# A change to a kernel

A Trainium2 kernel in raw Bass. Each change is traced through the code before it is run; then its result is given, and at the end why.

## The inputs

The reference program's inputs, by name, type and shape:

~~~text
x: float32 [8, 128, 128]
ctx_1024: float32 [8, 128, 128]
mask_BxS2_ff0: float32 [8, 128]
L0_attn_gate_w: float32 [128, 1, 7]
L0_attn_gate_b: float32 [128]
L0_attn_cand_w: float32 [128, 1, 7]
L0_attn_cand_b: float32 [128]
L0_attn_log_decay: float32 [128]
L0_attn_out_w: float32 [128, 128]
L0_attn_out_b: float32 [128]
L0_attn_norm_w: float32 [128]
L0_xattn_Wq: float32 [128, 128]
L0_xattn_bq: float32 [128]
L0_xattn_Wk: float32 [128, 128]
L0_xattn_bk: float32 [128]
L0_xattn_Wv: float32 [128, 128]
L0_xattn_bv: float32 [128]
L0_xattn_Wp: float32 [128, 128]
L0_xattn_bp: float32 [128]
L0_ffn_router_gate: float32 [8, 128]
L0_ffn_w_gate: float32 [8, 512, 128]
L0_ffn_router_up: float32 [8, 128]
L0_ffn_w_up: float32 [8, 512, 128]
L0_ffn_router_down: float32 [8, 512]
L0_ffn_w_down: float32 [8, 128, 512]
~~~

## The kernel

This version passes the check below. Parts that the changes do not touch are left out, as marked.

~~~python
from contextlib import ExitStack
import concourse.bass as bass
from concourse import mybir
F32 = mybir.dt.float32
F32R = mybir.dt.float32r
BF16 = mybir.dt.bfloat16
U32 = mybir.dt.uint32
ALU = mybir.AluOpType
ACT = mybir.ActivationFunctionType
AX_X = mybir.AxisListType.X
P = 128
B = 8
HB = 4
TP = 2
W2 = TP * P
TAPS = 7
PAD = TAPS // 2
ROW = P + 2 * PAD
HEADS, DH = 16, 8
NG = 4
NS = 4
E = 8
I = 512
IC = I // P
SCALE = float(DH) ** -0.5
RMS_EPS = 1.1920929e-07
LN_EPS = 1e-05
WCH = 1024
NCH = 3 * E * I // WCH
WBUF = 3
CPW = E * I // WCH
CAUSAL = -3.3895313892515355e38
C_GW, C_CW, C_GB, C_CB, C_LD = 0, TAPS, 2 * TAPS, 2 * TAPS + 1, 2 * TAPS + 2
C_QLOW = C_LD + 1
C_KLOW = C_QLOW + 1
C_AS = C_KLOW + 1
C_AW = C_AS + 1
C_AM = C_AW + 1
C_BK, C_BQ = C_AM + 1, C_AM + 2
NCOL = C_BQ + 1
NAT = 512
BATCH = [range(0, 2), range(2, 4), range(4, 8)]
BY_PE = 2
A_ROWS = 5
A_K, A_Q, A_T = 0, NG * P, 2 * NG * P
A_COLS = 2 * NG * P + W2
M_COLS = B * P
R_OB, R_NW, R_BV, R_BP, R_HM, R_IO = 0, P, 2 * P, 3 * P, 4 * P, 4 * P + NS * P
NROW = R_IO + E
COPIES = 4
MASK_HI, MASK_LO, MAX_HI, MAX_LO = range(COPIES - 1, 4 * COPIES, COPIES)
EARLY = {'PE': [('WM', 9), ('GC', 0), ('GC', 1), ('O', 0), ('C1', 0), ('KN', 0), ('K', 0), ('X1', 0), ('C1', 1), ('V', 0), ('KN', 1), ('Q', 0), ('V', 1), ('C1', 2), ('S', 0, 0), ('O', 1), ('S', 0, 1), ('C1', 3), ('C1', 4), ('A', 0), ('X1', 1), ('ST', 0, 0), ('ST', 0, 1), ('C1', 5), ('C1', 6), ('PV', 0, 0), ('C1', 7), ('PV', 0, 1), ('WO', 0), ('S', 1, 0), ('C1', 8), ('C1', 9), ('X2', 0), ('QN', 0), ('LG', 0), ('C1', 10), ('C1', 11), ('C1', 12), ('C1', 13), ('S', 1, 1), ('T', 0), ('T', 1), ('A', 1)], 'ACT': [('AX',), ('GT', 0), ('O', 0), ('KE', 0), ('X1', 0), ('KN', 0), ('W', 0), ('GT', 1), ('QE', 0), ('W', 1), ('KN', 1), ('O', 1), ('X1', 1), ('W', 2), ('W', 3), ('ST', 0, 0), ('ST', 0, 1), ('DC',), ('W', 4), ('W', 6), ('X2', 0), ('LG', 0), ('QN', 0), ('W', 5), ('T', 0), ('T', 1), ('W', 7)], 'DVE': [('GC', 0), ('AX',), ('GT', 0), ('GC', 1, 0), ('GC', 1, 1), ('O', 0), ('GC', 1, 2), ('QW',), ('GC', 1, 3), ('N1', 0), ('N1A', 0), ('GC', 1, 4), ('GC', 1, 5), ('GC', 1, 6), ('N1B', 0), ('KE', 0), ('KN', 0), ('GT', 1), ('V', 0), ('MX',), ('QE', 0), ('KN', 1), ('WL', 1, 0), ('O', 1), ('S', 0, 0), ('S', 0, 1), ('N1', 1), ('N1A', 1), ('V', 1), ('NM', 0), ('A', 0), ('N1B', 1), ('WL', 1, 1), ('RD',), ('WL', 3, 1), ('WL', 3, 0), ('PV', 0, 1), ('WO', 0), ('N2', 0), ('S', 1, 0), ('LG', 0), ('WL', 5, 1), ('T', 0), ('QN', 0), ('S', 1, 1), ('NM', 1), ('A', 1), ('T', 1)], 'POOL': [('GT', 0), ('N1', 0), ('N1B', 0), ('WL', 0, 0), ('GT', 1), ('WL', 0, 1), ('VM', 0), ('N1', 1), ('N1B', 1), ('WL', 2, 1), ('X1', 0), ('WL', 2, 0), ('ST', 0, 0), ('X1', 1), ('ST', 0, 1), ('WL', 4, 1), ('N2', 0), ('WL', 6, 0), ('WL', 6, 1), ('WL', 4, 0), ('XE', 0), ('XE', 1), ('XE', 2), ('WL', 5, 0), ('XE', 3), ('WL', 7, 1), ('VM', 1), ('WL', 7, 0)], 'SP': [('KN', 0), ('W', 0), ('MX',), ('MS',), ('W', 1), ('W', 3), ('W', 2), ('KN', 1), ('W', 4), ('QN', 0), ('W', 5), ('W', 6)]}
LATE = {'ACT': [(5.0, ('W', 11)), (1.5, ('W', 10)), (2.0, ('W', 9)), (2.0, ('W', 8))], 'DVE': [(2.0, ('WL', 8, 0)), (2.0, ('WL', 8, 1)), (5.5, ('WL', 11, 0)), (3.5, ('WL', 9, 1)), (9.0, ('WL', 10, 0)), (2.0, ('WL', 9, 0)), (3.0, ('WL', 10, 1)), (7.0, ('WL', 11, 1))], 'POOL': [], 'SP': [(-3.5, ('W', 7)), (9.5, ('W', 8))]}
TURNED = 2
TILE_AT = [1.0, 3.0, 2.0, 5.0, 10.0, 10, 10.5, 13.0, 13.0, 14.0, 17.0, 16.5, 17.5, 18.5, 24.0]
SCALED_AT = [23.0, 28.5, 33.0, 35.0, 35.0, 36.5, 38.0, 41.5, 44.0]
PAIR_AT = [8.5, 9.0]
SPAN = {1: (-2.5, 6.5), 2: (7.0, 23.5)}
BRANCH_AT = [-3.5, 7.5, 11.0, 13.0, 15.5, 16.9, 19.0]
def tile_plan(t):
    nxt = t + 1
    steps = [("A", t), ("VM", nxt), ("ST", t, 0), ("ST", t, 1), ("PV", t, 0), ("PV", t, 1), ("S", nxt, 0), ("WO", t),
             ("S", nxt, 1), ("N2", t), ("NM", nxt), ("X2", t), ("LG", t)]
    steps = [(at, step) for at, step in zip(TILE_AT, steps) if step[1] < B]
    if t < TURNED:
        steps += list(zip(TILE_AT[-2:], [("XE", 4 * t), ("XE", 4 * t + 1)]))
    else:
        scaled = [(what, 4 * t + k) for what in ("XE", "T") for k in range(4)]
        steps += list(zip(SCALED_AT, [("CG", t)] + scaled))
    if t % TP == TP - 1 and nxt < B:
# ... lines 71 to 107 left out
def schedule(engine):
    per_tile = 3 * E
    attention = []
    for t in range(1, B):
        start, end = SPAN.get(t, (per_tile * (t - 2), per_tile * (t - 1)))
        attention += [(start + (end - start) * at / per_tile, step) for at, step in tile_plan(t)]
    attention += list(zip(BRANCH_AT, [("GT", 2), ("O", 2), ("N1", 2), ("N1A", 2), ("N1B", 2), ("X1", 2), ("QN", 1)]))
    attention.sort(key=lambda x: x[0])
    plan = list(EARLY[engine])
    early = [step for steps in EARLY.values() for step in steps]
    attention = [x for x in attention if x[1] not in early] + LATE.get(engine, [])
    attention.sort(key=lambda x: x[0])
    now = 0
    for t in range(B + 1):
        for step in expert_plan(t):
            if step[0] in "GUD":
                while attention and attention[0][0] <= now:
                    plan.append(attention.pop(0)[1])
                now += 1
            plan.append(step)
            if step[0] == "T" and step[1] < 4 * TURNED and step[1] % 4 < 2:
                plan.append(("XE", step[1] + 2))
    return plan
def decoder_layer(nc, x_tok, x_t, ctx_t, cols, rows, aux, out_w, w_q, w_k, w_v, w_p, w_kn, w_qn,
                  r_gu, r_down, w_gate, w_up, w_down, out):
    with ExitStack() as ctx:
        def sb(name, shape, dt=F32):
            return ctx.enter_context(nc.sbuf_tensor(name, shape, dt))
        def sem(name):
            return ctx.enter_context(nc.semaphore(name))
        XT = sb("XT", [P, B, ROW])
        X = sb("X", [P, B, P])
        CT = sb("CT", [P, B * P])
        AUX = sb("AUX", [P, A_COLS], F32R)
        CO = sb("CO", [P, NCOL])
        RO = sb("RO", [P, NROW])
        OW = sb("OW", [P, P])
        WQ = sb("WQ", [P, NG, P])
        WK = sb("WK", [P, NG, P])
        WV = sb("WV", [P, P])
        WKN = sb("WKN", [P, P])
        WQN = sb("WQN", [P, P])
        BQS = sb("BQS", [P, 1])
        WP = sb("WP", [P, P])
        RGU = sb("RGU", [P, 2 * E])
        RD = sb("RD", [P, IC * E])
        RDH = sb("RDH", [P, IC * E], F32R)
        RDL = sb("RDL", [P, IC * E], F32R)
        ID = sb("ID", [P, P])
        IDB = sb("IDB", [P, P], BF16)
        CM = sb("CM", [P, P], BF16)
        DIAG = sb("DIAG", [P, TAPS, P])
        DEC = sb("DEC", [P, 1])
        HGB = sb("HGB", [P, 1])
        MHALF = sb("MHALF", [P, HB])
        WH = sb("WH", [P, 3, E * I], F32R)
        WL = sb("WL", [P, 3, E * I], F32R)
        CAND = sb("CAND", [P, HB * P])
        GATE = sb("GATE", [P, HB * P])
        Y = sb("Y", [P, B, P])
        MS = sb("MS", [P, B])
        RS = sb("RS", [P, B])
        ST6 = sb("ST6", [P, HB, 6])
        MV = sb("MV", [P, B, 2])
        RSTD = sb("RSTD", [P, B])
        X1T = sb("X1T", [P, B * P])
        LOW = sb("LOW", [P, NG * W2], F32R)
        HIGH_LOW = LOW[:, :].rearrange("p (j t) -> p j t", j=2)
        QS = sb("QS", [P, NG, W2], F32R)
        KS = sb("KS", [P, NG, W2], F32R)
        QSA = sb("QSA", [P, NG, P], F32R)
        VB = CT[:, :].rearrange("p (t d) -> p t d", t=B)
        VM = sb("VM", [P, 2, NS, P])
        NM = sb("NM", [P, NS, NG])
        NMS = sb("NMS", [P, NG, P])
        PT = sb("PT", [P, NS, NG, P])
        RC = sb("RC", [P, P])
        OT = sb("OT", [P, P])
        ZST = sb("ZST", [P, 6])
        ZMV = sb("ZMV", [P, 2])
        ZR = sb("ZR", [P, 1])
        X2T = sb("X2T", [P, P])
        LG = sb("LG", [P, 2, E])
        V8 = sb("V8", [P, 2, 8])
        I8 = sb("I8", [P, 2, 8], U32)
        IF = sb("IF", [P, 2, 2])
        DV = sb("DV", [P, 2])
        EX = sb("EX", [P, 2])
        SM = sb("SM", [P, 2])
        P0 = sb("P0", [P, 2])
        P1 = sb("P1", [P, 2])
        OH = sb("OH", [P, 2, E])
        CGU = sb("CGU", [P, B, 2, E])
        XH = sb("XH", [P, 2, E * P], F32R)
        XL = sb("XL", [P, 2, E * P], F32R)
        ITH = sb("ITH", [P, I], F32R)
        ITL = sb("ITL", [P, I], F32R)
        LT = sb("LT", [E, P])
        DLG = sb("DLG", [P, E])
        DV8 = sb("DV8", [P, 8])
        DI8 = sb("DI8", [P, 8], U32)
        DIF = sb("DIF", [P, 2])
        DD = sb("DD", [P, 1])
        DE = sb("DE", [P, 1])
        DS = sb("DS", [P, 1])
        DP = sb("DP", [P, 2])
        DC = sb("DC", [P, 2, E])
        CD = sb("CD", [P, E])
# ... lines 216 to 218 left out
        CGT = CAND[0:2 * E, 0:P]
        KD = nc.dram_tensor("KD", (P, COPIES, B * P), F32, kind="Internal").ap()
        QD = nc.dram_tensor("QD", (P, COPIES, B * P), F32, kind="Internal").ap()
        MD = nc.dram_tensor("MD", (2 + DH, B * P), F32, kind="Internal").ap()
        CGD = nc.dram_tensor("CGD", (B, 2 * E * P), F32, kind="Internal").ap()
        ROOM = sb("ROOM", [P, WBUF * WCH])
        RAW = ROOM[:, :].rearrange("p (s c) -> p s c", s=WBUF)
        XE = XT[:, :, :].rearrange("p b r -> p (b r)")[:, 0:1024].rearrange("p (s e t) -> p s e t", s=2, e=4)
        CB = ROOM[:, 0:2048].rearrange("p (r e t) -> p r e t", r=2, e=E)
        TH = DIAG[:, 0:IC, :].rearrange("p a b -> p (a b)")
        YD = ROOM[:, 2560:2816].rearrange("p (s t) -> p s t", s=2)
        OUT = ROOM[:, 2816:3072].rearrange("p (s t) -> p s t", s=2)
        INT = GATE
        PS = ctx.enter_context(nc.psum_tensor("PS", [P, 8, 512], F32))
        B_GC, B_CC, B_O = [0, 2, 3], 2, [1, 4, 4]
        PAIRS, LATER = [5, 0], 5
        FIRST_JOBS = 7
        ONE = 7
        TURN, LOGIT = 0, 4
        AUX_RAW = PT[0:A_ROWS, :, :, :].rearrange("p a b c -> p (a b c)")
        AUX_LOW = XH[0:A_ROWS, :, :].rearrange("p a b -> p (a b)")
        MASKS = XL[0:A_ROWS, 0, :]
# ... lines 241 to 248 left out
        c_id = sem("c_id")
        c_dg = sem("c_dg")
        c_dve = sem("c_dve")
        c_act = sem("c_act")
        c_dgc = sem("c_dgc")
        c_aux = sem("c_aux")
        dv = sem("dv")
        pl = sem("pl")
        w_hi = [sem("w_hi0"), sem("w_hi1"), sem("w_hi2")]
        w_lo = [sem("w_lo0"), sem("w_lo1"), sem("w_lo2")]
        pe_gc = sem("pe_gc")
        pe_cc = sem("pe_cc")
        pe_p = sem("pe_p")
        pe_n = sem("pe_n")
        pe_v = sem("pe_v")
        pe_o = sem("pe_o")
        pe_x1 = sem("pe_x1")
        pe_s = sem("pe_s")
        pe_aug = sem("pe_aug")
# ... lines 268 to 343 left out
        NLK, NLT, NLQ = 4 * 16, 4 * 16, 3 * 16
        def flat(ap):
            return ap.rearrange("p a b -> p (a b)")
        def product_bank(t, which):
            return 1 + (4 * t + which) % 3
        def turn_bank(k):
            return LOGIT if k in (1, 3) else TURN
        def down_bank(t, half):
            return product_bank(t + 1, 2 + half if t + 1 < B else half)
        def inner(t):
            return (ITH[:, :], ITL[:, :]) if t + 1 < B else (XH[:, 0, 0:I], XL[:, 0, 0:I])
        def tokens_of(j):
            return slice(BATCH[j][0] * P, (BATCH[j][-1] + 1) * P)
        def part_of(j):
            return tokens_of(j) if j < BY_PE else slice(0, HB * P)
        def batch_of(t):
            return next(j for j, tiles in enumerate(BATCH) if t in tiles)
        def tile_of_pair(t):
            return slice(t % TP * P, (t % TP + 1) * P)
# ... lines 363 to 365 left out
        def natural_bank(*job):
            return pair_bank(*job) if job in jobs else LOGIT
        def natural_tokens(what, n):
            return (n * NAT, NAT) if what == "KN" else ((W2, W2), (2 * W2, NAT))[n]
        def pair_bank(*job):
            n = jobs.index(job)
            return PAIRS[n % 2] if n < FIRST_JOBS else LATER
        def job_before(*job):
            n = jobs.index(job)
            same = [j for j in jobs[:n] if pair_bank(*j) == pair_bank(*job)]
            return same[-1] if same else None
        logit_jobs = [x for x in plan if x in (("KN", 0), ("KN", 1), ("QN", 0), ("T", 1), ("T", 3), ("O", 1), ("O", 2),
                                               ("L", 0))]
        w_src = [w_gate, w_up, w_down]
        def chunk(c):
            return c // CPW, (c % CPW) * WCH
        def chunks_in(b, n):
            return len(range(b, n, WBUF))
        @block.sync
        def _(sp):
# ... lines 386 to 394 left out
            sp.dma_start(XT[:, HB:B, PAD:PAD + P], x_t[:, HB:B, :]).then_inc(ld_x[2], 16)
            for c in range(WBUF):
                w, o = chunk(c)
                sp.dma_start(RAW[:, c, :], w_src[w][:, o:o + WCH]).then_inc(ld_w[c], 16)
            for x in schedule("SP"):
                what, args = x[0], x[1:]
                if what == "W" and args[0] + WBUF < NCH:
                    c = args[0] + WBUF
                    w, o = chunk(c)
                    sp.wait_ge(w_lo[c % WBUF], 2 * (c // WBUF))
                    sp.dma_start(RAW[:, c % WBUF, :], w_src[w][:, o:o + WCH]).then_inc(ld_w[c % WBUF], 16)
                elif what == "MX":
                    sp.wait_ge(c_aux, 5)
                    sp.dma_start(MD[0:2], MASKS[3:5, :].bitcast(F32)).then_inc(st_m, 16)
                    sp.dma_start(MD[2:4], MASKS[0:2, :].bitcast(F32)).then_inc(st_m, 16)
                    sp.dma_start(MD[4:2 + DH], AUX[32:32 + DH - 2, 0:M_COLS].bitcast(F32)).then_inc(st_m, 16)
                elif what == "MS":
                    sp.wait_ge(st_m, 48)
                    for dst, first in ((KD, 0), (QD, 2)):
                        sp.dma_start(dst[:, COPIES - 1, :].rearrange("(h d) t -> h d t", d=DH),
                                     MD[None, first:first + DH, :].broadcast_to([HEADS, DH, B * P])).then_inc(st_s, 16)
                elif what in ("KN", "QN"):
                    n, = args
                    first, count = natural_tokens(what, n)
                    sp.wait_ge(d_nat, naturals.index(x) + 1)
                    for j in range(3):
                        low = j == (2 if what == "KN" else 1)
                        sp.dma_start((KD if what == "KN" else QD)[:, j, first:first + count],
                                     HIGH_LOW[:, int(low), 0:count].bitcast(F32)).then_inc(st_n, 16)
                elif what == "KL":
                    u, = args
                    tokens = slice(u * W2, (u + 1) * W2)
                    sp.wait_ge(st_s, 32)
                    sp.wait_ge(st_n, 48 * (naturals.index(("KN", u // 2)) + 1))
                    sp.wait_ge(pe_st, 2 * TP * u)
                    sp.dma_start(KS[:, :, :].bitcast(F32),
                                 KD[:, :, tokens].rearrange("(g p) j t -> (p j) g t", g=NG)).then_inc(ld_ks, 16)
                elif what == "QL":
                    u, = args
                    tokens = slice(u * W2, (u + 1) * W2)
                    sp.wait_ge(st_n, 48 * (naturals.index(("QN", u // 2)) + 1))
                    sp.wait_ge(pe_s, 2 * TP * u)
                    sp.wait_ge(d_qsa, TP * u)
                    sp.dma_start(QS[:, :, :].bitcast(F32),
                                 QD[:, :, tokens].rearrange("(g p) j t -> (p j) g t", g=NG)).then_inc(ld_qs, 16)
                elif what == "CG":
                    t, = args
                    sp.wait_ge(a_cg, t - TURNED + 1)
                    sp.dma_start(CGD[t].rearrange("(e t) -> e t", t=P), CGT).then_inc(cg_st, 16)
                    if t == TURNED:
                        for split in w_lo:
                            sp.wait_ge(split, 2 * NCH // WBUF)
                        sp.wait_ge(f_t, 4 * TURNED)
                    sp.wait_ge(cg_st, 16 * (t - TURNED + 1))
                    for r in range(2):
                        sp.wait_ge(f_l, 4 * t - 2 + 2 * r)
                        sp.dma_start(CB[:, r, :, :].rearrange("p e t -> p (e t)"),
                                     CGD[t, r * E * P:(r + 1) * E * P].partition_broadcast(P)).then_inc(ld_cb[r], 16)
                elif what == "F":
                    t, = args
                    sp.wait_ge(f_out, t + 1)
# ... lines 456 to 459 left out
        def _(pool):
            g = nc.gpsimd
            steps = [0]
            def step(ins):
                steps[0] += 1
                ins.then_inc(pl, 1)
                return steps[0]
# ... lines 467 to 469 left out
            n = step(g.memset(CM[:, :], 0.0))
            pool.wait_ge(pl, n)
            g.affine_select(out=ID[:, :], in_=ID[:, :], compare_op=ALU.not_equal, fill=1.0, base=0,
                            pattern=[[-1, P]], channel_multiplier=1).then_inc(c_id, 1)
            g.affine_select(out=CM[:, :], in_=CM[:, :], compare_op=ALU.is_ge, fill=CAUSAL, base=0,
                            pattern=[[-1, P]], channel_multiplier=1).then_inc(c_id, 1)
            pool.wait_ge(c_id, 2)
            g.tensor_copy(IDB[:, :], ID[:, :]).then_inc(c_id, 1)
            g.memset(NMS[:, :, :], 0.0)
            g.memset(MHALF[:, :], -0.5).then_inc(c_id, 1)
            g.memset(AUX[:, :].bitcast(F32), 0.0).then_inc(c_id, 1)
            pool.wait_ge(c_id, 6)
            def inv_sqrt(dst, src, scale, eps, n):
                pool.wait_ge(pl, step(g.tensor_scalar(dst, src, scale, eps, ALU.mult, ALU.add)))
                return g.tensor_tensor(dst, dst, MHALF[:, 0:n], ALU.pow)
            pool.wait_ge(ld_r, 16)
            pool.wait_ge(ld_t, NLT)
            for x in schedule("POOL"):
                what, args = x[0], x[1:]
                if what == "GT":
                    j, = args
                    tiles = BATCH[j]
                    some = slice(tiles[0], tiles[-1] + 1)
                    g.tensor_tensor(Y[:, some, :], X[:, some, :],
                                    RO[:, None, R_OB:R_OB + P].broadcast_to([P, len(tiles), P]), ALU.add)\
                        .then_inc(p_xb, 1)
                elif what == "WL":
                    c, h = args
                    w, o = chunk(c)
                    o += h * WCH // 2
                    pool.wait_ge(w_hi[c % WBUF], c // WBUF + 1)
                    g.tensor_tensor(WL[:, w, o:o + WCH // 2], RAW[:, c % WBUF, h * WCH // 2:(h + 1) * WCH // 2],
                                    WH[:, w, o:o + WCH // 2].bitcast(F32), ALU.subtract)\
                        .then_inc(w_lo[c % WBUF], 1)
                elif what == "N1":
                    j, = args
                    tiles = BATCH[j]
                    some = slice(tiles[0], tiles[-1] + 1)
                    pool.wait_ge(a_ms, tiles[-1] + 1)
                    inv_sqrt(RS[:, some], MS[:, some], 1.0 / P, RMS_EPS, len(tiles)).then_inc(p_rs, 1)
                elif what == "N1B":
                    j, = args
                    tiles = BATCH[j]
                    some = slice(tiles[0], tiles[-1] + 1)
                    pool.wait_ge(d_mv, j + 1)
                    inv_sqrt(RSTD[:, some], MV[:, some, 1], 1.0, LN_EPS, len(tiles)).then_inc(p_r1, 1)
                elif what == "X1":
                    j, = args
                    tiles = BATCH[j]
                    pool.wait_ge(pe_x1, j + 1)
                    some = Y[:, tiles[0]:tiles[-1] + 1, :]
                    g.tensor_tensor(some, some, RO[:, None, R_BP:R_BP + P].broadcast_to([P, len(tiles), P]), ALU.add)\
                        .then_inc(p_x1b, 1)
                elif what == "VM":
                    t, = args
                    pool.wait_ge(d_vb, t // HB + 1)
                    if t >= 2:
                        pool.wait_ge(pe_pv, 2 * (t - 1))
                    g.tensor_tensor(VM[:, t % 2, :, :], VB[:, t, None, :].broadcast_to([P, NS, P]),
                                    RO[:, R_HM:R_HM + NS * P].rearrange("p (s d) -> p s d", s=NS),
                                    ALU.mult).then_inc(p_vm, 1)
                elif what == "ST":
                    t, p = args
                    pool.wait_ge(a_exp, 2 * t + p + 1)
                    v = PT[:, 2 * p:2 * p + 2, :, :].rearrange("k s g q -> k (s g) q")
                    g.affine_select(out=v, in_=v, compare_op=ALU.is_ge, fill=0.0, base=0,
                                    pattern=[[0, 2 * NG], [1, P]], channel_multiplier=-1).then_inc(p_sel, 1)
                elif what == "N2":
                    t, = args
                    pool.wait_ge(d_mv2, t + 1)
                    inv_sqrt(ZR[:, :], ZMV[:, 1:2], 1.0, LN_EPS, 1).then_inc(p_r2, 1)
                elif what == "XE":
                    k, = args
                    t, r, q = k // 4, k // 2 % 2, k % 2
                    if k == 0:
                        pool.wait_ge(pe_cc, 1)
                    if t < TURNED:
                        if k >= 2:
                            pool.wait_ge(f_t, k - 1)
                        if k % 4 == 0:
                            pool.wait_ge(d_cgu, t + 1)
                        g.tensor_tensor(XE[:, k % 2, :, :], X[:, t, None, :].broadcast_to([P, 4, P]),
                                        CGU[:, t, r, 4 * q:4 * q + 4, None].broadcast_to([P, 4, P]), ALU.mult)\
                            .then_inc(f_xe, 1)
                    else:
                        pool.wait_ge(ld_cb[r], 16 * (t - TURNED + 1))
                        pool.wait_ge(a_x2, t + 1)
                        cb = CB[:, r, 4 * q:4 * q + 4, :]
                        g.tensor_tensor(cb, cb, X2T[:, None, :].broadcast_to([P, 4, P]), ALU.mult).then_inc(f_xe, 1)
                elif what == "F":
                    pool.wait_ge(f_mv, args[0] + 1)
                    inv_sqrt(R1[:, :], M2[:, 1:2], 1.0, LN_EPS, 1).then_inc(f_r, 1)
        @block.scalar
        def _(act):
# ... lines 564 to 566 left out
            act.dma_start(RGU[:, :], r_gu).then_inc(ld_t, 16)
            act.dma_start(RD[:, :], r_down).then_inc(ld_t, 16)
            act.dma_start(WQ[:, :, :], w_q).then_inc(ld_q, 16)
            act.dma_start(WP[:, :], w_p).then_inc(ld_q, 16)
# ... lines 571 to 573 left out
            def low_free(*job):
                order = schedule("ACT")
                before = [j for j in order[:order.index(job)] if j[0] in ("KE", "QE", "KN", "QN")]
                if before and before[-1] in naturals:
                    act.wait_ge(st_n, 48 * (naturals.index(before[-1]) + 1))
                elif before:
                    act.wait_ge(d_st, 1 if before[-1][0] == "KE" else 2)
            def low_rows(j, bank, low):
                act.wait_ge(pe_p, j + 1)
                s.activation(LOW[:, :], flat(PS[:, bank:bank + 2, :]), ACT.Copy, scale=low).then_inc(a_low, 1)
            for x in schedule("ACT"):
                what, args = x[0], x[1:]
                if what == "W":
                    c, = args
                    w, o = chunk(c)
                    act.wait_ge(ld_w[c % WBUF], 16 * (c // WBUF + 1))
                    s.copy(WH[:, w, o:o + WCH], RAW[:, c % WBUF, :]).then_inc(w_hi[c % WBUF], 1)
                elif what == "AX":
                    act.wait_ge(ld_a, 16)
                    aux_q = AUX_RAW[:, A_Q:A_T]
                    s.activation(aux_q, aux_q, ACT.Copy, scale=CO[0:A_ROWS, C_AS:C_AS + 1]).then_inc(c_aux, 1)
                    s.activation(AUX_LOW[:, A_T:A_T + M_COLS], AUX_RAW[:, A_T:A_T + M_COLS], ACT.Copy,
                                 scale=CO[0:A_ROWS, C_AM:C_AM + 1]).then_inc(c_aux, 1)
                    act.wait_ge(c_aux, 1)
                    s.activation(AUX_LOW[:, 0:A_T], AUX_RAW[:, 0:A_T], ACT.Copy,
                                 scale=CO[0:A_ROWS, C_AW:C_AW + 1]).then_inc(c_aux, 1)
                elif what == "DC":
                    act.wait_ge(pe_gc, len(BATCH))
                    for k in range(TAPS):
                        s.activation(DIAG[:, k, :], ID[:, :], ACT.Copy, scale=CO[:, C_CW + k:C_CW + k + 1])\
                            .then_inc(c_dgc, 1)
                elif what == "GT":
                    j, = args
                    part = part_of(j)
# ... lines 608 to 618 left out
                    s.activation(GATE[:, part], PS[:, B_GC[j], 0:P * len(BATCH[j])], ACT.Tanh, bias=HGB[:, :],
                                 scale=0.5).then_inc(a_tg, 1)
                elif what == "KE":
                    u, = args
                    low_free(*x)
# ... lines 624 to 638 left out
                elif what == "O":
                    j, = args
                    act.wait_ge(d_y, j + 1)
                    for i in BATCH[j]:
                        if i:
                            act.wait_ge(a_ms, i)
                        s.activation(GATE[:, 0:P], Y[:, i, :], ACT.Square, accum_out=MS[:, i:i + 1]).then_inc(a_ms, 1)
                elif what == "X1":
                    j, = args
# ... lines 648 to 686 left out
                elif what == "G" and args[1] == E - 1:
# ... lines 688 to 691 left out
                    else:
                        act.wait_ge(pe_cc, 1)
                    s.activation(TH[:, :], PS[:, product_bank(t, 0), :], ACT.Tanh, scale=0.5).then_inc(f_th, 1)
                elif what == "IT":
                    t, = args
# ... lines 697 to 707 left out
        def _(pe):
            mm, transpose = nc.tensor.matmul, nc.tensor.transpose
            def job_read(what, t, p=0):
                if what in ("KN", "QN"):
                    pe.wait_ge(d_nat, naturals.index((what, t)) + 1)
                elif what == "K":
                    pe.wait_ge(d_st, 2 * t + 1)
                elif what == "Q":
                    pe.wait_ge(d_st, 2 * t + 2)
                elif what == "S":
                    pe.wait_ge(d_max, 2 * t + p + 1)
                else:
                    pe.wait_ge(a_exp, 2 * t + p + 1)
            def free_pair(*job):
                before = job_before(*job)
                if before:
                    job_read(*before)
                elif pair_bank(*job) == PAIRS[1]:
                    pe.wait_ge(a_x1, 1)
                return pair_bank(*job)
            def tap(bank, j, k):
                tiles = BATCH[j]
                return mm(PS[:, bank, 0:P * len(tiles)].rearrange("p (b t) -> p b t", b=len(tiles)), DIAG[:, k, :],
                          XT[:, tiles[0]:tiles[-1] + 1, k:k + P], start=k == 0, stop=k == TAPS - 1)
            def free_logit(*job):
                n = logit_jobs.index(job)
                if n:
                    what, k = logit_jobs[n - 1]
                    if what in ("KN", "QN"):
                        pe.wait_ge(d_nat, naturals.index((what, k)) + 1)
                    elif what == "T":
                        pe.wait_ge(f_l, k + 1)
                    elif what == "O":
                        pe.wait_ge(a_x1, k + 1)
            def project(pair, w, xt, u, cols):
                for g in range(NG):
                    out = PS[:, pair + g // 2, g % 2 * W2:(g % 2 + 1) * W2]
                    mm(out, w[:, g, :], xt[:, u * W2:(u + 1) * W2], start=True, stop=False)
                    tokens = A_T + u * W2
                    last = mm(out, AUX[:, cols + g * P:cols + (g + 1) * P],
                              AUX[:, tokens:tokens + W2], start=False, stop=True)
                return last
            for x in plan:
# ... lines 751 to 888 left out
                elif what == "WO":
# ... lines 890 to 893 left out
                    mm(PS[:, ONE, 2 * P:3 * P], OT[:, :], WP[:, :], start=True, stop=True).then_inc(pe_wo, 1)
                elif what == "X2":
                    t, = args
                    pe.wait_ge(d_x2, t + 1)
                    transpose(PS[:, ONE, 0:P], X[:, t, :], ID[:, :]).then_inc(pe_x2, 1)
                elif what == "LG":
                    t, = args
                    pe.wait_ge(a_x2, t + 1)
# ... lines 902 to 908 left out
                elif what == "T" and args[0] < 4 * TURNED:
# ... lines 910 to 917 left out
                    if k == 6:
                        pe.wait_ge(f_itl, 1)
                    for e in range(4):
                        last = transpose(PS[:, turn_bank(k), e * P:(e + 1) * P], XE[:, k % 2, e, :], ID[:, :])
                    last.then_inc(f_t, 1)
                elif what in ("G", "U"):
                    t, e = args
                    r = int(what == "U")
                    if t == 0 and e == 0:
                        for b, q in enumerate(w_lo):
                            pe.wait_ge(q, 2 * chunks_in(b, CPW * (r + 1)))
                    if r == 0 and e == 0 and t == 0:
                        pe.wait_ge(a_x1, 1)
                    if r == 1 and e == 0 and t == 0:
                        pe.wait_ge(a_tc, len(BATCH))
                    if r == 1 and e == 0 and t == 1:
                        pe.wait_ge(a_tg, len(BATCH))
                    if e % 4 == 0:
                        pe.wait_ge(f_l, 4 * t + 2 * r + e // 4 + 1)
                    if e == 0 and t >= 1 + r:
# ... lines 938 to 941 left out
                    cut = slice(e * P, (e + 1) * P)
                    for n, (a, w) in enumerate(((XH, WH), (XH, WL), (XL, WH))):
                        last = mm(PS[:, product_bank(t, r), :], a[:, r, cut], w[:, r, e * I:(e + 1) * I],
                                  start=e == 0 and n == 0, stop=e == E - 1 and n == 2)
# ... lines 946 to 957 left out
                elif what == "L":
# ... lines 959 to 967 left out
                    for c in range(IC):
                        for n, (w, a) in enumerate(((RDH, high), (RDL, high), (RDH, low))):
                            last = mm(PS[0:E, LOGIT, 0:P], w[:, c * E:(c + 1) * E], a[:, c * P:(c + 1) * P],
                                      start=c == 0 and n == 0, stop=c == IC - 1 and n == 2)
# ... lines 972 to 976 left out
                elif what == "D":
                    t, half, c = args
                    high, low = inner(t)
                    if c == 0 and t == B - 1:
                        pe.wait_ge(f_a0 if half else f_itl, B - 1 + (not half))
                    elif c == 0:
                        if half == 0:
                            pe.wait_ge(f_itl, t + 1)
                            if t:
                                pe.wait_ge(f_acc, t)
                            for q in w_lo:
                                pe.wait_ge(q, 2 * NCH // WBUF)
                        elif t + 1 < B:
                            pe.wait_ge(f_sg, t + 2)
                    o = c * E * P + half * 512
                    cut = slice(c * P, (c + 1) * P)
                    for n, (a, w) in enumerate(((high, WH), (high, WL), (low, WH))):
                        last = mm(PS[:, down_bank(t, half), :], a[:, cut], w[:, 2, o:o + 512],
                                  start=c == 0 and n == 0, stop=c == IC - 1 and n == 2)
                    if c == IC - 1:
                        last.then_inc(f_d1 if half else f_d0, 1)
        @block.vector
        def _(dve):
            v = nc.vector
            steps = [0]
            def step(ins):
                steps[0] += 1
                ins.then_inc(dv, 1)
                return steps[0]
            def link(ins):
                dve.wait_ge(dv, step(ins))
            def stack(j, S, bank):
                dve.wait_ge(a_low, j + 1)
                v.tensor_tensor(flat(S), flat(PS[:, bank:bank + 2, :]), LOW[:, :].bitcast(F32),
                                ALU.subtract).then_inc(d_st, 1)
            dve.wait_ge(ld_c, 16)
            dve.wait_ge(c_id, 2)
            for k in range(TAPS):
                v.tensor_scalar(DIAG[:, k, :], ID[:, :], CO[:, C_GW + k:C_GW + k + 1], None, ALU.mult)\
                    .then_inc(c_dg, 1)
            v.tensor_scalar(HGB[:, :], CO[:, C_GB:C_GB + 1], 0.5, None, ALU.mult).then_inc(c_dve, 1)
            step(v.tensor_scalar(BQS[:, :], CO[:, C_BQ:C_BQ + 1], SCALE, None, ALU.mult))
            for x in schedule("DVE"):
                what, args = x[0], x[1:]
                if what == "WL":
                    c, h = args
                    w, o = chunk(c)
                    o += h * WCH // 2
                    dve.wait_ge(w_hi[c % WBUF], c // WBUF + 1)
                    v.tensor_tensor(WL[:, w, o:o + WCH // 2], RAW[:, c % WBUF, h * WCH // 2:(h + 1) * WCH // 2],
                                    WH[:, w, o:o + WCH // 2].bitcast(F32), ALU.subtract)\
                        .then_inc(w_lo[c % WBUF], 1)
                elif what == "GC":
                    j, *taps = args
                    tiles = BATCH[j]
                    dve.wait_ge(ld_x[j], 16)
                    acc = CAND[:, tokens_of(j)].rearrange("p (b t) -> p b t", b=len(tiles))
                    for k in taps or range(TAPS):
                        xs = XT[:, tiles[0]:tiles[-1] + 1, k:k + P]
                        wk = CO[:, C_CW + k:C_CW + k + 1]
                        if k:
                            dve.wait_ge(dv, tapped)
                        if k == 0:
                            tapped = step(v.tensor_scalar(acc, xs, wk, None, ALU.mult))
                        elif k < TAPS - 1:
                            tapped = step(v.scalar_tensor_tensor(acc, xs, wk, acc, ALU.mult, ALU.add))
                        else:
                            v.scalar_tensor_tensor(acc, xs, wk, acc, ALU.mult, ALU.add).then_inc(d_cand, 1)
                elif what == "QW":
                    dve.wait_ge(ld_q, NLQ)
                    v.tensor_scalar(WQ[:, :, :], WQ[:, :, :], SCALE, None, ALU.mult).then_inc(c_dve, 1)
                    v.tensor_scalar(WQN[:, :], WQN[:, :], SCALE, None, ALU.mult).then_inc(c_dve, 1)
                elif what == "AX":
                    dve.wait_ge(c_aux, 3)
                    dve.wait_ge(c_id, 6)
                    v.tensor_tensor(AUX[0:A_ROWS, :], AUX_RAW[:, 0:A_COLS], AUX_LOW[:, 0:A_COLS].bitcast(F32), ALU.subtract)\
                        .then_inc(c_aux, 1)
                elif what == "MX":
                    dve.wait_ge(c_aux, 4)
                    v.tensor_tensor(MASKS, AUX_RAW[:, A_T:A_T + M_COLS], AUX_LOW[:, A_T:A_T + M_COLS].bitcast(F32),
                                    ALU.subtract).then_inc(c_aux, 1)
                elif what == "RD":
                    dve.wait_ge(ld_t, NLT)
                    v.tensor_copy(RDH[:, :], RD[:, :]).then_inc(d_rd, 1)
                    dve.wait_ge(d_rd, 1)
                    v.tensor_tensor(RDL[:, :], RD[:, :], RDH[:, :].bitcast(F32), ALU.subtract).then_inc(d_rd, 1)
                elif what == "KE":
                    u, = args
# ... lines 1065 to 1068 left out
                elif what == "GT":
# ... lines 1070 to 1075 left out
                    for o in range(part.start, part.stop, P):
                        v.tensor_tensor_scan(CAND[:, o:o + P], DEC[:, :].broadcast_to([P, P]),
                                             GATE[:, o:o + P], 0.0, ALU.mult, ALU.add).then_inc(d_ht, 1)
                elif what in ("KN", "QN"):
                    n, = args
# ... lines 1081 to 1086 left out
                elif what == "V":
                    h, = args
                    dve.wait_ge(pe_v, h + 1)
                    v.tensor_tensor(VB[:, HB * h:HB * h + HB, :], PS[:, ONE, :].rearrange("p (t d) -> p t d", t=HB),
                                    RO[:, None, R_BV:R_BV + P].broadcast_to([P, HB, P]), ALU.add).then_inc(d_vb, 1)
                elif what == "O":
                    j, = args
# ... lines 1094 to 1121 left out
                elif what == "N1B":
# ... lines 1123 to 1125 left out
                    for i in BATCH[j]:
                        v.tensor_scalar(Y[:, i, :], Y[:, i, :], MV[:, i, 0:1], RSTD[:, i:i + 1],
                                        ALU.subtract, ALU.mult).then_inc(d_x1, 1)
                elif what == "S":
                    t, p = args
# ... lines 1131 to 1145 left out
                elif what == "A":
# ... lines 1147 to 1150 left out
                    v.tensor_tensor(QSA[:, :, :], PS[:, ONE, :].rearrange("r (g q) -> r g q", g=NG),
                                    QS[:, :, tile_of_pair(t)].bitcast(F32), ALU.add).then_inc(d_qsa, 1)
                elif what == "PV" and args[1] == 1:
                    t, _ = args
# ... lines 1155 to 1159 left out
                elif what == "WO":
                    t, = args
                    dve.wait_ge(pe_wo, t + 1)
                    dve.wait_ge(p_x1b, batch_of(t) + 1)
                    v.tensor_tensor(Y[:, t, :], PS[:, ONE, 2 * P:3 * P], Y[:, t, :], ALU.add).then_inc(d_z, 1)
                    dve.wait_ge(d_z, t + 1)
                    link(v.bn_stats(ZST[:, :], Y[:, t, :]))
# ... lines 1167 to 1173 left out
                elif what == "LG":
# ... lines 1175 to 1182 left out
                    if t:
                        dve.wait_ge(a_ex, t)
                    v.tensor_tensor(DV[:, :], V8[:, :, 1], V8[:, :, 0], ALU.subtract).then_inc(d_dv, 1)
                    for a in range(2):
                        c = step(v.max_index(I8[:, a, :], V8[:, a, :], LG[:, a, :]))
# ... lines 1188 to 1191 left out
                    def wide(ap):
                        return ap.broadcast_to([P, 2, E])
# ... lines 1194 to 1200 left out
                    link(v.tensor_tensor(OH[:, :, :], OH[:, :, :], wide(P1[:, :, None]), ALU.mult))
                    v.tensor_tensor(cg, cg, OH[:, :, :], ALU.add).then_inc(d_cgu, 1)
                elif what == "T":
                    k, = args
# ... lines 1205 to 1225 left out
                elif what == "IT":
                    t, = args
                    dve.wait_ge(f_ith, t + 1)
                    high, low = inner(t)
                    v.tensor_tensor(low, PS[:, TURN, :], high.bitcast(F32), ALU.subtract).then_inc(f_itl, 1)
                elif what == "LL":
                    t, = args
# ... lines 1233 to 1235 left out
                    link(v.max(DV8[:, :], DLG[:, :]))
                    v.tensor_tensor(DD[:, :], DV8[:, 1:2], DV8[:, 0:1], ALU.subtract).then_inc(f_dd, 1)
                    link(v.max_index(DI8[:, :], DV8[:, :], DLG[:, :]))
                    step(v.tensor_copy(DIF[:, :], DI8[:, 0:2]))
# ... lines 1240 to 1275 left out
def kernel(**inputs):
# ... lines 1277 to 1280 left out
    def c(v):
        return np.ascontiguousarray(v)
# ... lines 1283 to 1285 left out
    def stacked(w):
        g = np.arange(NG)[:, None]
        idx = (NS * g + slot[None, :]) * DH + (row // COPIES)[None, :]
        return np.where(used, w[..., idx], np.float32(0))
    def marks(*which):
        return np.isin(row, which).astype(np.float32)[:, None]
# ... lines 1292 to 1299 left out
    def for_groups(v):
        return np.tile(v[:, 0], NG)
# ... lines 1302 to 1334 left out
    args = [nc.dram_tensor(n, v.shape, mybir.dt.from_np(v.dtype), kind="ExternalInput").ap() for n, v in arrays.items()]
    out = nc.dram_tensor("y_out", (B, P, P), F32, kind="ExternalOutput").ap()
# ... lines 1337 to 1340 left out
~~~

## The check

Each version is built for the chip and then run in the instruction-level simulator with its race detector on. The run must end, and the outputs must be finite and agree with the reference within bounds. A version can fail by a data race, a semaphore race, a deadlock, NaN or inf, wrong values, a read of memory that it has not written, or a refusal by the build. The simulator fills memory that was never written with NaN and refuses most reads of bytes that still belong to an earlier tile.

## Change 1, to the kernel above

~~~diff
--- before.py
+++ after.py
@@ -49,8 +49,8 @@
 NROW = R_IO + E
 COPIES = 4
 MASK_HI, MASK_LO, MAX_HI, MAX_LO = range(COPIES - 1, 4 * COPIES, COPIES)
-EARLY = {'PE': [('WM', 9), ('GC', 0), ('GC', 1), ('O', 0), ('C1', 0), ('KN', 0), ('K', 0), ('X1', 0), ('C1', 1), ('V', 0), ('KN', 1), ('Q', 0), ('V', 1), ('C1', 2), ('S', 0, 0), ('O', 1), ('S', 0, 1), ('C1', 3), ('C1', 4), ('A', 0), ('X1', 1), ('ST', 0, 0), ('ST', 0, 1), ('C1', 5), ('C1', 6), ('PV', 0, 0), ('C1', 7), ('PV', 0, 1), ('WO', 0), ('S', 1, 0), ('C1', 8), ('C1', 9), ('X2', 0), ('QN', 0), ('LG', 0), ('C1', 10), ('C1', 11), ('C1', 12), ('C1', 13), ('S', 1, 1), ('T', 0), ('T', 1), ('A', 1)], 'ACT': [('AX',), ('GT', 0), ('O', 0), ('KE', 0), ('X1', 0), ('KN', 0), ('W', 0), ('GT', 1), ('QE', 0), ('W', 1), ('KN', 1), ('O', 1), ('X1', 1), ('W', 2), ('W', 3), ('ST', 0, 0), ('ST', 0, 1), ('DC',), ('W', 4), ('W', 6), ('X2', 0), ('LG', 0), ('QN', 0), ('W', 5), ('T', 0), ('T', 1), ('W', 7)], 'DVE': [('GC', 0), ('AX',), ('GT', 0), ('GC', 1, 0), ('GC', 1, 1), ('O', 0), ('GC', 1, 2), ('QW',), ('GC', 1, 3), ('N1', 0), ('N1A', 0), ('GC', 1, 4), ('GC', 1, 5), ('GC', 1, 6), ('N1B', 0), ('KE', 0), ('KN', 0), ('GT', 1), ('V', 0), ('MX',), ('QE', 0), ('KN', 1), ('WL', 1, 0), ('O', 1), ('S', 0, 0), ('S', 0, 1), ('N1', 1), ('N1A', 1), ('V', 1), ('NM', 0), ('A', 0), ('N1B', 1), ('WL', 1, 1), ('RD',), ('WL', 3, 1), ('WL', 3, 0), ('PV', 0, 1), ('WO', 0), ('N2', 0), ('S', 1, 0), ('LG', 0), ('WL', 5, 1), ('T', 0), ('QN', 0), ('S', 1, 1), ('NM', 1), ('A', 1), ('T', 1)], 'POOL': [('GT', 0), ('N1', 0), ('N1B', 0), ('WL', 0, 0), ('GT', 1), ('WL', 0, 1), ('VM', 0), ('N1', 1), ('N1B', 1), ('WL', 2, 1), ('X1', 0), ('WL', 2, 0), ('ST', 0, 0), ('X1', 1), ('ST', 0, 1), ('WL', 4, 1), ('N2', 0), ('WL', 6, 0), ('WL', 6, 1), ('WL', 4, 0), ('XE', 0), ('XE', 1), ('XE', 2), ('WL', 5, 0), ('XE', 3), ('WL', 7, 1), ('VM', 1), ('WL', 7, 0)], 'SP': [('KN', 0), ('W', 0), ('MX',), ('MS',), ('W', 1), ('W', 3), ('W', 2), ('KN', 1), ('W', 4), ('QN', 0), ('W', 5), ('W', 6)]}
-LATE = {'ACT': [(5.0, ('W', 11)), (1.5, ('W', 10)), (2.0, ('W', 9)), (2.0, ('W', 8))], 'DVE': [(2.0, ('WL', 8, 0)), (2.0, ('WL', 8, 1)), (5.5, ('WL', 11, 0)), (3.5, ('WL', 9, 1)), (9.0, ('WL', 10, 0)), (2.0, ('WL', 9, 0)), (3.0, ('WL', 10, 1)), (7.0, ('WL', 11, 1))], 'POOL': [], 'SP': [(-3.5, ('W', 7)), (9.5, ('W', 8))]}
+EARLY = {'PE': [('WM', 4), ('WM', 1), ('WM', 1), ('GC', 0), ('GC', 1), ('O', 0), ('C1', 0), ('KN', 0), ('K', 0), ('X1', 0), ('C1', 1), ('V', 0), ('KN', 1), ('Q', 0), ('V', 1), ('C1', 2), ('S', 0, 0), ('O', 1), ('S', 0, 1), ('C1', 3), ('C1', 4), ('A', 0), ('X1', 1), ('ST', 0, 0), ('ST', 0, 1), ('C1', 5), ('C1', 6), ('PV', 0, 0), ('C1', 7), ('PV', 0, 1), ('WO', 0), ('S', 1, 0), ('C1', 8), ('C1', 9), ('X2', 0), ('QN', 0), ('LG', 0), ('C1', 10), ('C1', 11), ('C1', 12), ('C1', 13), ('S', 1, 1), ('T', 0), ('T', 1), ('A', 1)], 'ACT': [('AX',), ('GT', 0), ('O', 0), ('KE', 0), ('X1', 0), ('KN', 0), ('W', 0), ('WM', 0), ('GT', 1), ('QE', 0), ('W', 1), ('WM', 1), ('KN', 1), ('O', 1), ('X1', 1), ('W', 2), ('WM', 2), ('W', 3), ('WM', 3), ('ST', 0, 0), ('ST', 0, 1), ('DC',), ('W', 4), ('WM', 4), ('W', 6), ('WM', 6), ('X2', 0), ('LG', 0), ('QN', 0), ('W', 5), ('WM', 5), ('T', 0), ('T', 1), ('W', 7), ('WM', 7)], 'DVE': [('GC', 0), ('AX',), ('GT', 0), ('GC', 1, 0), ('GC', 1, 1), ('O', 0), ('GC', 1, 2), ('QW',), ('GC', 1, 3), ('N1', 0), ('N1A', 0), ('GC', 1, 4), ('GC', 1, 5), ('GC', 1, 6), ('N1B', 0), ('KE', 0), ('KN', 0), ('GT', 1), ('V', 0), ('MX',), ('QE', 0), ('KN', 1), ('O', 1), ('S', 0, 0), ('S', 0, 1), ('N1', 1), ('N1A', 1), ('V', 1), ('NM', 0), ('A', 0), ('N1B', 1), ('RD',), ('PV', 0, 1), ('WO', 0), ('N2', 0), ('S', 1, 0), ('LG', 0), ('T', 0), ('QN', 0), ('S', 1, 1), ('NM', 1), ('A', 1), ('T', 1)], 'POOL': [('GT', 0), ('N1', 0), ('N1B', 0), ('WL', 0), ('GT', 1), ('VM', 0), ('WL', 1), ('N1', 1), ('N1B', 1), ('X1', 0), ('WL', 2), ('ST', 0, 0), ('X1', 1), ('ST', 0, 1), ('WL', 3), ('WL', 4), ('N2', 0), ('WL', 6), ('XE', 0), ('XE', 1), ('XE', 2), ('XE', 3), ('WL', 5), ('WL', 7), ('VM', 1)], 'SP': [('KN', 0), ('W', 0), ('MX',), ('MS',), ('W', 1), ('W', 3), ('W', 2), ('KN', 1), ('W', 4), ('QN', 0), ('W', 5), ('W', 6)]}
+LATE = {'ACT': [(5.0, ('W', 11)), (5.2, ('WM', 11)), (1.5, ('W', 10)), (1.7, ('WM', 10)), (2.0, ('W', 9)), (2.2, ('WM', 9)), (2.0, ('W', 8)), (2.2, ('WM', 8))], 'DVE': [], 'POOL': [(5.8, ('WL', 11)), (2.3, ('WL', 10)), (2.8000000000000003, ('WL', 9)), (2.8000000000000003, ('WL', 8))], 'SP': [(-3.5, ('W', 7)), (9.5, ('W', 8))]}
 TURNED = 2
 TILE_AT = [1.0, 3.0, 2.0, 5.0, 10.0, 10, 10.5, 13.0, 13.0, 14.0, 17.0, 16.5, 17.5, 18.5, 24.0]
 SCALED_AT = [23.0, 28.5, 33.0, 35.0, 35.0, 36.5, 38.0, 41.5, 44.0]
@@ -255,6 +255,7 @@
         dv = sem("dv")
         pl = sem("pl")
         w_hi = [sem("w_hi0"), sem("w_hi1"), sem("w_hi2")]
+        w_neg = [sem("w_neg0"), sem("w_neg1"), sem("w_neg2")]
         w_lo = [sem("w_lo0"), sem("w_lo1"), sem("w_lo2")]
         pe_gc = sem("pe_gc")
         pe_cc = sem("pe_cc")
@@ -401,7 +402,7 @@
                 if what == "W" and args[0] + WBUF < NCH:
                     c = args[0] + WBUF
                     w, o = chunk(c)
-                    sp.wait_ge(w_lo[c % WBUF], 2 * (c // WBUF))
+                    sp.wait_ge(w_hi[c % WBUF], c // WBUF)
                     sp.dma_start(RAW[:, c % WBUF, :], w_src[w][:, o:o + WCH]).then_inc(ld_w[c % WBUF], 16)
                 elif what == "MX":
                     sp.wait_ge(c_aux, 5)
@@ -442,8 +443,8 @@
                     sp.wait_ge(a_cg, t - TURNED + 1)
                     sp.dma_start(CGD[t].rearrange("(e t) -> e t", t=P), CGT).then_inc(cg_st, 16)
                     if t == TURNED:
-                        for split in w_lo:
-                            sp.wait_ge(split, 2 * NCH // WBUF)
+                        for split in w_hi:
+                            sp.wait_ge(split, NCH // WBUF)
                         sp.wait_ge(f_t, 4 * TURNED)
                     sp.wait_ge(cg_st, 16 * (t - TURNED + 1))
                     for r in range(2):
@@ -494,13 +495,11 @@
                                     RO[:, None, R_OB:R_OB + P].broadcast_to([P, len(tiles), P]), ALU.add)\
                         .then_inc(p_xb, 1)
                 elif what == "WL":
-                    c, h = args
+                    c, = args
                     w, o = chunk(c)
-                    o += h * WCH // 2
-                    pool.wait_ge(w_hi[c % WBUF], c // WBUF + 1)
-                    g.tensor_tensor(WL[:, w, o:o + WCH // 2], RAW[:, c % WBUF, h * WCH // 2:(h + 1) * WCH // 2],
-                                    WH[:, w, o:o + WCH // 2].bitcast(F32), ALU.subtract)\
-                        .then_inc(w_lo[c % WBUF], 1)
+                    pool.wait_ge(w_neg[c % WBUF], c // WBUF + 1)
+                    pool.dma_start(WL[:, w, o:o + WCH], w_src[w][:, o:o + WCH],
+                                   accum_op=ALU.add).then_inc(w_lo[c % WBUF], 16)
                 elif what == "N1":
                     j, = args
                     tiles = BATCH[j]
@@ -588,6 +587,12 @@
                     w, o = chunk(c)
                     act.wait_ge(ld_w[c % WBUF], 16 * (c // WBUF + 1))
                     s.copy(WH[:, w, o:o + WCH], RAW[:, c % WBUF, :]).then_inc(w_hi[c % WBUF], 1)
+                elif what == "WM":
+                    c, = args
+                    w, o = chunk(c)
+                    act.wait_ge(w_hi[c % WBUF], c // WBUF + 1)
+                    s.activation(WL[:, w, o:o + WCH], WH[:, w, o:o + WCH].bitcast(F32), ACT.Copy, scale=-1.0)\
+                        .then_inc(w_neg[c % WBUF], 1)
                 elif what == "AX":
                     act.wait_ge(ld_a, 16)
                     aux_q = AUX_RAW[:, A_Q:A_T]
@@ -925,7 +930,7 @@
                     r = int(what == "U")
                     if t == 0 and e == 0:
                         for b, q in enumerate(w_lo):
-                            pe.wait_ge(q, 2 * chunks_in(b, CPW * (r + 1)))
+                            pe.wait_ge(q, 16 * chunks_in(b, CPW * (r + 1)))
                     if r == 0 and e == 0 and t == 0:
                         pe.wait_ge(a_x1, 1)
                     if r == 1 and e == 0 and t == 0:
@@ -985,7 +990,7 @@
                             if t:
                                 pe.wait_ge(f_acc, t)
                             for q in w_lo:
-                                pe.wait_ge(q, 2 * NCH // WBUF)
+                                pe.wait_ge(q, 16 * NCH // WBUF)
                         elif t + 1 < B:
                             pe.wait_ge(f_sg, t + 2)
                     o = c * E * P + half * 512
@@ -1018,15 +1023,7 @@
             step(v.tensor_scalar(BQS[:, :], CO[:, C_BQ:C_BQ + 1], SCALE, None, ALU.mult))
             for x in schedule("DVE"):
                 what, args = x[0], x[1:]
-                if what == "WL":
-                    c, h = args
-                    w, o = chunk(c)
-                    o += h * WCH // 2
-                    dve.wait_ge(w_hi[c % WBUF], c // WBUF + 1)
-                    v.tensor_tensor(WL[:, w, o:o + WCH // 2], RAW[:, c % WBUF, h * WCH // 2:(h + 1) * WCH // 2],
-                                    WH[:, w, o:o + WCH // 2].bitcast(F32), ALU.subtract)\
-                        .then_inc(w_lo[c % WBUF], 1)
-                elif what == "GC":
+                if what == "GC":
                     j, *taps = args
                     tiles = BATCH[j]
                     dve.wait_ge(ld_x[j], 16)
~~~

### Trace

1. Hunks in order.
- `EARLY`: PE's `('WM', 9)` becomes `('WM', 4), ('WM', 1), ('WM', 1)`. ACT gains `('WM', c)` after each early W. DVE loses every WL. POOL takes whole-chunk `('WL', c)`, and VM 1 moves behind WL 7.
- `LATE`: ACT gains WM 8 to 11, POOL gains WL 8 to 11, DVE is emptied.
- New semaphores `w_neg[0..2]`.
- SP "W": the wait moves from `w_lo` to `w_hi`. SP "CG": the wait moves likewise, guarding ROOM before CB.
- POOL "WL": the subtract becomes an accumulating DMA from DRAM into WL, adding 16 to `w_lo`.
- ACT "WM": writes `-WH` into WL and increments `w_neg`.
- PE "G"/"U" and "D": counts go from 2 per chunk to 16 per chunk.
- DVE: the WL branch is removed.

2. Constants. NCH = 3*8*512/1024 = 12, CPW = 4 and WBUF = 3. Bank 0 holds chunks 0, 3, 6, 9; bank 1 holds 1, 4, 7, 10; bank 2 holds 2, 5, 8, 11. ACT's early W order is 0, 1, 2, 3, 4, 6, 5, 7. Late, by key, it is 10, 9, 8, 11, each with its WM. Inside every bank the order rises, so `w_hi` and `w_neg` counts name the right chunk. POOL issues 0, 1, 2, 3, 4, 6, 5, 7, then 10, 9, 8, 11: each of the 12 chunks exactly once.

3. Does the name WM collide between engines? ACT's chain tests "WM" for itself; PE's branch is left out. `schedule` uses EARLY's union only to filter `attention`, which holds no WM from the printed tile plan, and LATE is appended unfiltered. Fewer PE WM matmuls cannot be judged further, since those lines are left out.

4. Values. ACT writes WL = -WH for [P, 1024], and the DMA adds w from DRAM, giving w - WH, the old formula. WL is F32R and the source is F32 by the printed array dtypes, if the weights are float32. The Trainium skill ties both accumulate and cast to SWDGE, that is GpSimd; `pool.dma_start` is on that engine. Whether accumulate into F32R raises a builder complaint is not shown, so no refusal is forecast from it.

5. Does the accumulate read a WL that was not written? `pool.wait_ge(w_neg[c % WBUF], c // WBUF + 1)` precedes each issue. For c = 0 it needs 1, for c = 6 it needs 3, for c = 11 it needs 4. One ACT increment comes per chunk in rising order, so the -WH write is complete. Chunks occupy disjoint WL columns, so no two accumulates meet on bytes. ACT's own WM reads WH after `act.wait_ge(w_hi[...], c // WBUF + 1)`. Closed.

6. RAW reuse. The only remaining RAW reader is ACT's `s.copy(WH..., RAW...)`, which increments `w_hi`. SP, loading chunk 3, waits `w_hi[0] >= 1`; chunk 6 waits 2; chunk 11 waits `w_hi[2] >= 3`. All cover the previous reader. CG at TURNED waits 12//3 = 4 on each `w_hi`, so CB does not overwrite a live RAW slot. Closed.

7. Deadlock. POOL WL 0 needs ACT WM 0, which follows ACT KN 0; the POOL steps that KN 0's chain visibly depends on (N1 0, N1B 0) precede WL 0. WL 1 needs WM 1 after QE 0; QE 0 needs Q 0 and the SP store of KN 0, not POOL X1 0. WL 2 needs ACT X1 1, whose chain needs POOL N1B 1, placed earlier. WL 5 and 7 need ACT T 0 and T 1, whose XE 0 and XE 1 precede them. WL 11 at 5.8 waits on W 11, which waits for SP's W 8 at 9.5; SP needs only `w_hi[2] >= 3` there, from ACT W 8 at 2.0. The printed lines show no cycle.

8. Are the PE counts sufficient in total? D waits 16*12//3 = 64 on each bank; four DMAs of 16 make 64, so that wait is sound. G at t = 0, e = 0 waits 16*chunks_in(b, 4): bank 0 has 0 and 3, so 32; banks 1 and 2 have one chunk each, so 16. U waits 16*chunks_in(b, 8): 48, 48, 32. These are partial counts.

9. Can a partial count be met by other increments? Take bank 1 at G: PE waits `w_lo[1] >= 16`, meaning chunk 1. POOL issues chunk 1, later chunk 4 and chunk 7, all with `.then_inc(w_lo[c % WBUF], 16)`. Between them POOL waits on `w_neg`, never on `w_lo`. Is there another edge from chunk 1's completion to chunk 4's issue? In the old code SP's `sp.wait_ge(w_lo[c % WBUF], 2 * (c // WBUF))` held the load of chunk 4 until chunk 1 had been split, so increments beyond the threshold came after it. That edge is now `w_hi`: load 4 follows W 1, WM 4 follows W 4, DMA 4 follows WM 4. Nothing on this path waits for DMA 1 to land.

10. So DMAs 1, 4 and 7 may be in flight together on one semaphore. The Trainium skill says exactly this under why a DMA increments by 16: with two DMAs in flight on one semaphore, later engine completions fill the count, and one semaphore per in-flight slot is needed. It also says that DMAs through one engine or queue are not ordered in completing. A mix such as 9 from DMA 1 and 7 from DMA 4 satisfies 16, and PE reads WL chunk 1 while it is being written.

11. Bank 0 at G: 32 can be met by parts of chunks 0, 3 and 6, since WL 6 is early. Bank 1 at U: 48 can include chunk 10, because WL 10 at 2.3 precedes U at about 8. Bank 2 at U: 32 can include chunk 8. Does POOL's progress order the earlier completion indirectly? Between WL 1 and WL 4 POOL waits on `a_ms`, `d_mv`, `pe_x1`, `a_exp`, none downstream of `w_lo`; PE's first `w_lo` wait is at G, after the early list. No edge exists.

12. Remaining: the removed DVE WL took its `w_hi` wait along; RAW and WH had no other DVE use in that block. YD and OUT lie in RAW slot 2; D's full wait of 64 still implies every RAW read there.

13. Weighing. The partial `w_lo` waits at G and U can be met by increments of different unordered DMAs on every schedule, and the resulting early WL read is a data race that follows from it. The semaphore race is the first thing a detector meets. A builder objection to the accumulate is only possible. The forecast is a semaphore race on `w_lo`.

Verdict before the run: it fails with a semaphore race (chance of passing: 20 in 100).

### Result

The version failed with a semaphore race.

~~~text
SemaphoreRace: PE (I-1144) waits for semaphore $126 w_lo0 >= 32, which can be met by Pool (I-225) (incremented it to 16), Pool (I-250) (incremented it to 32) and also by Pool (I-250) (incremented it to 32), Pool (I-258) (incremented it to 48): on hardware the wait may pass after either.
~~~

## Trying a fix

Steps 9 to 11 found it: at `w_lo0 >= 32` (PE I-1144), Pool I-225, I-250 and I-258 are the DMAs of chunks 0, 3 and 6. POOL must wait for each bank's previous DMA before issuing the next; that also cures banks 1 and 2 and U's waits.

~~~diff
--- before.py
+++ after.py
@@ -499,4 +499,6 @@
                     w, o = chunk(c)
                     pool.wait_ge(w_neg[c % WBUF], c // WBUF + 1)
+                    if c >= WBUF:
+                        pool.wait_ge(w_lo[c % WBUF], 16 * (c // WBUF))
                     pool.dma_start(WL[:, w, o:o + WCH], w_src[w][:, o:o + WCH],
                                    accum_op=ALU.add).then_inc(w_lo[c % WBUF], 16)
~~~

Each bank issues its chunks in rising order, so the counts 16, 32 and 48 name exactly the earlier DMAs, and every later increment follows those that PE counts. The awaited DMAs are already issued and their completion needs no further POOL step, so no cycle is added. The total of 64 stays. What remains is a fault that the race hid, such as the accumulate into F32R or a left-out PE line. Chance of passing: 86 in 100.

The patched version passed the check.

The run confirms that the accumulating DMA and both schedules pass the check once the increments are ordered; the patched version was not run on a chip. The patch cures the fault and keeps the change. It gives up overlap of DMAs within a bank and holds POOL's later steps at each wait. The waits before chunks 3, 7 and 11 are more order than PE's printed counts need. No other printed place needs mending.

## Why change 1 failed

The deciding rule is that an increment beyond a wait's count must be ordered after the wait, or after the increments that it counts. The Trainium skill's DMA page supports it for hardware: DMAs in flight on one semaphore fill each other's counts.

In the passing kernel, SP's `sp.wait_ge(w_lo[c % WBUF], 2 * (c // WBUF))` gave that order by holding back each reload. A chip could read unfinished `WL` (not run).

The trace in hindsight. The forecast was right. Steps 8 to 11 decided it: partial counts, and no edge between the DMAs on one semaphore.

One false step is 7: "WL 5 and 7 need ACT T 0 and T 1". ACT runs `('W', 5), ('WM', 5), ('T', 0), ('T', 1)`, so WL 7 follows them and WL 5 does not. That step also partly rests on left-out QE and X1 lines.

The patched version passes with the same accumulating DMA and the same schedules. That settles the builder doubt of step 4 and the deadlock question of step 7 for the check. The data race of step 13 stems from the same cause, and the ordered increments remove it.

To carry over. When a change moves or removes a wait, or turns a step that increments a semaphore into a DMA, check every wait for less than that semaphore's total. Each increment that the wait does not count must be ordered after the wait or after the increments that it counts; otherwise it can meet the wait.
